# A change to a kernel

A Trainium2 kernel in raw Bass. Each change is traced through the code before it is run; then its result is given, and at the end why.

## The inputs

The reference program's inputs, by name, type and shape:

~~~text
x: float32 [32, 128, 128]
cond_512: float32 [32, 64]
itok_BxS_0_999: int32 [32, 128]
itok_BxS_0_4: int32 [32, 128]
cond_64: float32 [32, 64]
fside_Bx32_0: float32 [32, 32]
mask_BxS_ik0: int32 [32, 128]
L0_cond_k_aff_w: float32 [128, 64]
L0_cond_k_aff_b: float32 [128]
L0_cond_k_w: float32 [128, 128]
L0_cond_k_b: float32 [128]
L0_cond_o_aff_w: float32 [128, 64]
L0_cond_o_aff_b: float32 [128]
L0_cond_o_w: float32 [128, 128]
L0_cond_o_b: float32 [128]
L0_ffn_sim_matrix: float32 [128, 16]
L0_ffn_gates: float32 [16]
L0_ffn_q_proj: float32 [16, 128, 128]
L0_ffn_k_proj: float32 [16, 128, 128]
L0_ffn_v_proj: float32 [16, 128, 128]
L0_ffn_o_proj: float32 [16, 128, 128]
L1_cond_pw_g: float32 [125, 128]
L1_cond_pw_b: float32 [125, 128]
L1_cond_cp_g: float32 [5, 128]
L1_cond_cp_b: float32 [5, 128]
L1_cond_tm_g: float32 [5, 128]
L1_cond_tm_b: float32 [5, 128]
L1_cond_ms_g: float32 [3, 128]
L1_cond_ms_b: float32 [3, 128]
L1_cond_mem_W1: float32 [64, 128]
L1_cond_mem_b1: float32 [128]
L1_cond_mem_W2: float32 [128, 128]
L1_cond_mem_b2: float32 [128]
L1_cond_mem_g: float32 [128]
L1_cond_mem_be: float32 [128]
L1_cond_noi_W1: float32 [64, 128]
L1_cond_noi_b1: float32 [128]
L1_cond_noi_W2: float32 [128, 128]
L1_cond_noi_b2: float32 [128]
L1_cond_noi_g: float32 [128]
L1_cond_noi_be: float32 [128]
L1_cond_res_W1: float32 [32, 128]
L1_cond_res_b1: float32 [128]
L1_cond_res_W2: float32 [128, 128]
L1_cond_res_b2: float32 [128]
L1_cond_res_g: float32 [128]
L1_cond_res_be: float32 [128]
L1_cond_int_W1: float32 [768, 128]
L1_cond_int_b1: float32 [128]
L1_cond_int_W2: float32 [128, 128]
L1_cond_int_b2: float32 [128]
L1_cond_int_g: float32 [128]
L1_cond_int_be: float32 [128]
L1_cond_aw: float32 [6]
L1_ffn_router_w: float32 [8, 128]
L1_ffn_w_gate: float32 [8, 256, 128]
L1_ffn_w_up: float32 [8, 256, 128]
L1_ffn_w_down: float32 [8, 128, 256]
~~~

## The kernel

This version passes the check below. Parts that the changes do not touch are left out, as marked.

~~~python
from contextlib import ExitStack
import concourse.bass as bass
from concourse import mybir
F32 = mybir.dt.float32
F32R = mybir.dt.float32r
I32 = mybir.dt.int32
U32 = mybir.dt.uint32
ALU = mybir.AluOpType
ACT = mybir.ActivationFunctionType
AX = mybir.AxisListType.X
P = 128
NBATCH = 32
NTOK = NBATCH * P
TILES = 4
BLK = TILES * P
NBLK = NTOK // BLK
HEADS = 16
HD = P // HEADS
E0 = 16
E1 = 8
HID = 256
GROUP = NBLK // 2
EXPERT_ROWS = GROUP * BLK
MTILES = 2 * GROUP * BLK // P + E1 - 1
SORTED_ROWS = E1 * EXPERT_ROWS + (E1 - 1) * P
PAD_ROWS = 2 * MTILES * P
ROW = P + 2
XS_RING = 10
RES_RING = 8
RING = 3
QH = 4
LO = 32
# ... lines 33 to 38 left out
    def at(self, b, name):
        return self.sem, b * len(self.names) + self.place[name] + 1
    def up(self, b, name):
        self.n += 1
        assert self.at(b, name)[1] == self.n, (name, b, self.n)
        return self.sem, 1
class Once:
    def __init__(self, engine):
        self.engine, self.reached = engine, {}
    def wait_ge(self, sem, value):
        if value > self.reached.get(id(sem), 0):
            self.engine.wait_ge(sem, value)
            self.reached[id(sem)] = value
def view(ap, offset, dims):
    return bass.AP(ap.tensor, ap.offset + offset, [list(ap.ap[0])] + dims)
# ... lines 54 to 62 left out
def finish(*stages):
    while stages:
        stages = [stage for stage in stages if next(stage, False)]
def col(j):
    return slice(j * P, (j + 1) * P)
def tiles_of(ap):
    return ap.rearrange("p (t f) -> p t f", t=TILES)
def numbered(*stems):
    out = []
    for s in stems:
        out += [s] if isinstance(s, str) else [f"{s[0]}{k}" for k in range(s[1])]
# ... lines 74 to 80 stand in the diff
PROD = (-39, -35, -33, -32)
# ... lines 82 to 92 stand in the diff
    with ExitStack() as ctx:
        build(nc, ins, out, ctx)
def build(nc, ins, out, ctx):
    def semaphore(name):
        return ctx.enter_context(nc.semaphore(name))
    def signal(name, *steps):
        return Signal(semaphore(name), *steps)
    def whole(name, shape, dt=F32):
        return ctx.enter_context(nc.sbuf_tensor(name, shape, dt))[:]
# ... lines 102 to 104 left out
    def placed(where, layer, name, shape, dt=F32):
# ... lines 106 to 108 left out
        first = at_word.get((where, layer), 0)
# ... lines 110 to 113 left out
    def at(where, layer, name, shape, dt=F32):
        return placed(where, layer, name, shape, dt)[0]
    def several(n, where, layer, name, shape, dt=F32):
        return [at(where, layer, f"{name}{k}", shape, dt) for k in range(n)]
    bank = [ctx.enter_context(nc.psum_tensor(f"bank{k}", [P, 512], F32))[:] for k in range(8)]
    banks4 = [tiles_of(b) for b in bank]
    const = whole("const", [P, 272])
    ident, ones, iota = const[:, 0:128], const[:, 128:256], const[:, 256:272]
    sel_raw = whole("sel_raw", [LO + E0, E0])
    sel = whole("sel", [LO + E0, E0, P], F32R)
    x1 = whole("x1", [P, NBATCH, P])
    p0 = whole("p0", [P, 298])
    aw = whole("aw", [P, 6])
    p1 = whole("p1", [P, 1833])
    tabs_raw = whole("tabs_raw", [LO + 8, 3, P])
    idval = whole("idval", [LO + 8, 1])
    tok_ids = whole("tok_ids", [P, NBATCH], I32)
# ... lines 131 to 137 stand in the diff
    H, J, O = "heads", "projections", "outputs"
    wqkv = [at(J, 0, f"wqkv{h}", [P, E0, 3, P], F32R) for h in ("hi", "lo")]
    x0T = several(3, J, 0, "x0T", [P, BLK])
    lg = at(J, 0, "lg", [P, TILES, E0 + 1])
# ... lines 142 to 177 left out
    qT = several(3, O, 0, "qT", [P, BLK])
    pexp = at(O, 0, "pexp", [P, TILES, P])
    stage = [*qT, pexp.rearrange("p t s -> p (t s)")]
    v_tok = pexp
# ... lines 182 to 188 stand in the diff
    gates_rows, aw_rows, sim = p0[:, 260:276], p0[:, 276:282], p0[:, 282:298]
    demod = [norms[:, 0:32], norms[:, 32:64]]
    wff = at(J, 1, "wff", [P, E1, 2, 3 * HID], F32R)
    wff_byte = region[J]
    w_raw = nc.alloc_sbuf_tensor_at("w_raw", [P, E1, 2, 3 * HID], F32, offset=wff_byte)[:]
    W1 = p1[:, 0:768].rearrange("p (k o) -> p k o", k=6)
    W2, routerT, b2_rows = p1[:, 768:896], p1[:, 896:904], p1[:, 904:1032]
    mlp_W2 = [p1[:, 1032 + 128 * i:1160 + 128 * i] for i in range(3)]
    mlp_b2 = [p1[0:NBATCH, 1416 + 128 * i:1544 + 128 * i] for i in range(3)]
    pcol = {n: p1[:, 1800 + i:1801 + i] for i, n in enumerate(
# ... lines 199 to 201 left out
    upper, first_row, before_first = p2[:, 0:128], p2[:, 128:136], p2[:, 136:144]
# ... lines 203 to 209 left out
    mlp_o = at(H, 1, "mlp_o", [NBATCH, 3, P])
# ... lines 211 to 213 left out
    mlp_T = at(H, 1, "mlp_T", [P, 3, NBATCH])
    Wx = at(H, 1, "Wx", [P, P])
    base = at(H, 1, "base", [P, NBATCH])
    tabT = at(H, 1, "tabT", [P, 3, LO + 8])
    s1T, s1T_byte = placed(H, 1, "s1T", [P, BLK])
    tabs = [at(H, 1, "tabs_hl", [LO + 8, 4, P], F32R),
            nc.alloc_sbuf_tensor_at("tabs_tmp", [LO + 8, 4, P], F32R, offset=s1T_byte)[:]]
    bias_raw = at(H, 1, "bias_raw", [LO + 8, P])
    ids, ids_byte = zip(*(placed(H, 1, f"ids{k}", [LO + 8, BLK], I32) for k in range(2)))
    onehot = [nc.alloc_sbuf_tensor_at(f"onehot{k}", [LO + 8, BLK], F32R, offset=ids_byte[k])[:] for k in range(2)]
# ... lines 224 to 226 left out
    rstd = several(2, H, 1, "rstd", [P, 4, TILES])
    z1 = at(H, 1, "xn", [P, TILES, P])
    z2 = at(H, 1, "pn", [P, TILES, P])
    fT = several(3, H, 1, "fT", [P, BLK])
    gT = [fT[0], fT[1], at(H, 1, "gT", [P, BLK])]
    h2 = at(H, 1, "h2", [P, TILES, P])
    yT = at(H, 1, "yT", [P, BLK])
    yx = [at(H, 1, "yx0", [P, TILES, 2, ROW]), at(J, 1, "yx1", [P, TILES, 2, ROW])]
    rl = at(H, 1, "rl", [P, TILES, E1])
    top1 = at(H, 1, "top1", [P, TILES, 8])
    topi1 = at(H, 1, "topi1", [P, TILES, 8], U32)
# ... lines 238 to 244 stand in the diff
    pos = several(2, H, 1, "pos", [P, 2, TILES], U32)
    filled = at(H, 1, "filled", [P, E1])
    n_tiles = at(H, 1, "n_tiles", [1, E1], I32)
    tile_sum = at(H, 1, "tile_sum", [1, E1 + 1, E1])
# ... lines 249 to 264 left out
    sorted_rows = [nc.dram_tensor(f"sorted{k}", (SORTED_ROWS, ROW), F32, kind="Internal").ap() for k in range(2)]
    planes = nc.dram_tensor("planes", (PAD_ROWS + 2 * NTOK, P), F32, kind="Internal").ap()
    loaded = {n: semaphore("ld_" + n) for n in ("const", "p64", "p0", "sel", "x1", "p1", "tabs", "idval", "tok",
                                                "pm64", "pm32", "p2")}
# ... lines 269 to 274 left out
    rows_written = [semaphore(f"rows_written{k}") for k in range(NBLK)]
# ... lines 276 to 297 left out
    route_act = signal("route_act", "square", "exp", "hi", "wT")
    route_pe = signal("route_pe", "logits", "turned")
    route_dve = signal("route_dve", *numbered(
# ... lines 301 to 308 left out
    qk_ready = signal("qk_ready", "q", "k")
    attn_act = signal("attn_act", *numbered(("q", 3), ("p", 4), "pT", "vT", "hi"))
# ... lines 311 to 317 stand in the diff
                                            ("n", 9), ("z", 3), "base", ("t", 6), "bias", ("hi", 4),
                                            ("tmp", 4), ("lo", 4), "marks", "filled"))
    cond_act = signal("cond_act", *numbered(("h", 3), ("T", 3)))
    tab_zeroed = signal("tab_zeroed", "tabT")
    ff_hi, ff_lo_dve, ff_lo = signal("ff_hi", "w"), signal("ff_lo_dve", "w"), signal("ff_lo", "w")
    norm_dve = signal("norm_dve", *["n1" + n for n in NORM], *["n2" + n for n in NORM])
    norm_act = signal("norm_act", *numbered(("n1z", 4), ("n2z", 4)))
    pn_pool = signal("pn_pool", "scaled", "shifted")
    feat_pe = signal("feat_pe", "t1", "t2", "tab2", "tab1", "t0", "tab0", "mixed", "h2")
    feat_act = signal("feat_act", *numbered("f1", "f2", "f0", ("s", 4)))
# ... lines 328 to 334 stand in the diff
                                            "before", "places", "place", "filled", "pos"))
    weights_dve = signal("weights_dve", "w0", "w1")
    map_dve = signal("map_dve", "counts", "tiles", "reset", "sum", "first", "reached", "expert", "starts", "start",
# ... lines 338 to 355 left out
    def cond_due(g, offset, stage_of):
        return stage_of(COND_AT.index(g - offset)) if g - offset in COND_AT else iter(())
    def tile_at(g, offset):
        for group, first in enumerate(TILES_AT):
            if 0 <= g - offset - first < MTILES:
                return MTILES * group + g - offset - first
        return -1
# ... lines 363 to 370 stand in the diff
        return choice_bank(b)[:, 64 + E1 * first:64 + E1 * last]
    def z_used(n):
# ... lines 373 to 396 left out
    def _(e):
        w = Once(e)
        def turn(dst, src):
            return e.transpose(dst, src, ident)
# ... lines 401 to 436 left out
        def logits(b):
# ... lines 438 to 441 left out
            for j in range(TILES):
                e.matmul(bank[7][:, 32 * j:32 * j + E0], x0[:, col(j)], sn, start=True, stop=True)
                i = e.matmul(bank[7][:, 32 * j + E0:32 * j + E0 + 1], x0sq[:, col(j)], ones[:, 0:1], start=True,
                             stop=True)
            i.then_inc(*route_pe.up(b, "logits"))
        def weights_turned(b):
# ... lines 448 to 453 stand in the diff
        def spread(n):
            b, k = divmod(n, E0)
            w.wait_ge(*setup_dve.at(0, "sel"))
            w.wait_ge(*route_act.at(b, "wT"))
            if n >= 1:
                w.wait_ge(*z_made.at(n - 1, "z"))
            e.matmul(bank[3], sel[:, k, :], wT[b % 2], start=True, stop=True).then_inc(
# ... lines 461 to 471 left out
        def project_lo(n):
            k = n % E0
            w.wait_ge(*z_split.at(n, "z"))
            for i in range(3):
                ins_ = e.matmul(bank[i], wqkv[0][:, k, i, :], zl[n % RING], start=False, stop=k == E0 - 1)
                if k == E0 - 1 and i < 2:
                    ins_.then_inc(*qk_ready.up(n // E0, ("q", "k")[i]))
            ins_.then_inc(*projected.up(n, "z"))
        def scores(b):
# ... lines 481 to 486 stand in the diff
        def p_turned(b):
            w.wait_ge(*attn_act.at(b, "p3"))
# ... lines 489 to 501 left out
        def project_out(b, k):
            j, four = k // 4, k % 4
            es = slice(4 * four, 4 * four + 4)
            ob = bank[4 + k % 2]
            w.wait_ge(*weight_lo.at(len(w_parts) - 1, "w"))
            w.wait_ge(*attn_dve.at(b, "lo"))
            if b > 0 or k > 1:
                n = 16 * b + k - 2
                w.wait_ge(*out_act.at(n // 16, f"e{4 * (n % 16) + 3}"))
            hi, lo = oh[b % 2][:, col(j)], ol[b % 2][:, col(j)]
            e.matmul(ob, hi, wo[0][:, es, :], start=True, stop=False)
# ... lines 513 to 519 stand in the diff
                ins_ = e.matmul(bank[7][:, 32 * i:32 * i + 32], wt, s, start=True, stop=True)
            ins_.then_inc(*cond_pe.up(0, "first"))
        def cond_second():
            w.wait_ge(*cond_act.at(0, "h2"))
            for i in range(3):
                ins_ = e.matmul(bank[7][0:NBATCH, 128 * i:128 * i + 128], mlp_h[:, i, :], mlp_W2[i], start=True,
                                stop=True)
# ... lines 527 to 550 stand in the diff
            i.then_inc(*feat_pe.up(b, "t1"))
        def turned_2(b):
            w.wait_ge(*feat_act.at(b, "f1"))
            w.wait_ge(*out_dve.at(b, "whole3"))
# ... lines 555 to 557 left out
        def turned_0(b):
# ... lines 559 to 562 left out
            i.then_inc(*feat_pe.up(b, "t0"))
        def table(b, k):
            w.wait_ge(*cond_dve.at(0, "lo3"))
            w.wait_ge(*feat_dve.at(b, "onehot"))
# ... lines 567 to 602 stand in the diff
            i.then_inc(*y_pe.up(b, "router"))
# ... lines 604 to 618 stand in the diff
        def tile_turned(t):
            w.wait_ge(xs_loaded[t % XS_RING], 16 * (t // XS_RING + 1))
# ... lines 621 to 623 left out
            turn(bank[0][:, 0:P], xs[t % XS_RING][:, 0:P]).then_inc(*xs_turned.up(t, "t"))
# ... lines 625 to 668 left out
        for g in range(FIRST, END):
# ... lines 670 to 685 left out
                project_out(out_block, out_step)
            if 0 <= g < NZ0:
# ... lines 688 to 702 stand in the diff
                tile_turned(t)
# ... lines 704 to 710 left out
            if t >= 0:
# ... lines 712 to 719 stand in the diff
            cond_due(g, TAB, lambda b: table(b, 2))
# ... lines 721 to 727 stand in the diff
        def rsqrt(sig, r, name, x, a, y):
            e.tensor_scalar(y.bitcast(I32), x.bitcast(I32), -0.5, float(RSQRT_SEED), ALU.mult, ALU.add).then_inc(
# ... lines 730 to 872 left out
            e.tensor_tensor(R[1], across(iota, E0), bc(r[4], E0), ALU.is_equal).then_inc(*s.up(b, "first"))
            e.tensor_tensor(R[2], across(iota, E0), bc(r[5], E0), ALU.is_equal).then_inc(*s.up(b, "second"))
# ... lines 875 to 877 left out
            e.tensor_tensor(R[1], R[1], R[2], ALU.add).then_inc(*s.up(b, "both"))
# ... lines 879 to 916 left out
            e.tensor_scalar(sm[:, 1, :], sm[:, 0, :], -P ** -0.5, None, ALU.mult).then_inc(*attn_dve.up(b, "scale"))
# ... lines 918 to 926 left out
        def values_lo(b):
            w.wait_ge(*attn_act.at(b, "hi"))
            if b > 1:
                w.wait_ge(*out_pe.at(b - 2, "g15"))
            e.tensor_tensor(ol[b % 2], bank[6], oh[b % 2].bitcast(F32), ALU.subtract).then_inc(
# ... lines 932 to 947 stand in the diff
            for k in range(6):
                e.tensor_scalar(W1[:, k, :], W1[:, k, :], aw[:, k:k + 1], None, ALU.mult).then_inc(
                    *cond_dve.up(0, f"w{k}"))
        def cond_sum():
            w.wait_ge(*outs_pe.at(NBLK - 1, "outs"))
            w.wait_ge(*cond_dve.at(0, "w5"))
            e.tensor_tensor(Wx, W1[:, 2, :], W1[:, 3, :], ALU.add).then_inc(*cond_dve.up(0, "wx0"))
            w.wait_ge(*cond_dve.at(0, "wx0"))
            e.tensor_tensor(Wx, Wx, W1[:, 4, :], ALU.add).then_inc(*cond_dve.up(0, "wx"))
        def cond_norm():
# ... lines 958 to 969 left out
            e.tensor_scalar(mlp_var[:, 0, :], mlp_mv[:, :, 1], 1e-5, None, ALU.add).then_inc(*s.up(0, "eps"))
            w.wait_ge(*s.at(0, "eps"))
            rsqrt(s, 0, "n", mlp_var[:, 0, :], *(mlp_var[:, 1 + i, :] for i in range(2)))
            for i in range(3):
                e.tensor_scalar(mlp_o[:, i, :], mlp_o[:, i, :], mlp_mv[:, i, 0:1], mlp_var[:, 0, i:i + 1],
                                ALU.subtract, ALU.mult).then_inc(*s.up(0, f"z{i}"))
# ... lines 976 to 982 stand in the diff
                for o in (0, LO):
                    e.tensor_copy(tabT[:, k, o + at_:o + at_ + width], src).then_inc(*s.up(0, f"t{n}"))
                    n += 1
# ... lines 986 to 992 stand in the diff
            for k in range(4):
                e.tensor_copy(tabs[0][:, k, :], raws[k]).then_inc(*s.up(0, f"hi{k}"))
            for k in range(4):
                e.tensor_copy(tabs[1][:, k, :], raws[k]).then_inc(*s.up(0, f"tmp{k}"))
            w.wait_ge(*s.at(0, "tmp3"))
# ... lines 998 to 1005 stand in the diff
            w.wait_ge(*ff_hi.at(n, "w"))
            e.tensor_tensor(lo, raw, hi.bitcast(F32), ALU.subtract).then_inc(*ff_lo_dve.up(n // 2, "w"))
            yield True
        def norm(s, b, pre, src, sets):
            st, mv, nr = stats[sets], mean_var[sets], rstd[sets]
            v, a, y = (nr[:, i, :] for i in range(3))
            for j in range(TILES):
                e.bn_stats(st[:, j, :], src[:, j, :]).then_inc(*s.up(b, f"{pre}bn{j}"))
                yield True
            w.wait_ge(*s.at(b, f"{pre}bn3"))
            for j in range(TILES):
                e.bn_aggr(mv[:, j, :], st[:, j, :]).then_inc(*s.up(b, f"{pre}ag{j}"))
                yield True
            w.wait_ge(*s.at(b, f"{pre}ag3"))
            e.tensor_scalar(v, mv[:, :, 1], 1e-5, None, ALU.add).then_inc(*s.up(b, f"{pre}eps"))
            yield True
            w.wait_ge(*s.at(b, f"{pre}eps"))
            e.tensor_scalar(y.bitcast(I32), v.bitcast(I32), -0.5, float(RSQRT_SEED), ALU.mult, ALU.add).then_inc(
                *s.up(b, f"{pre}seed"))
            yield True
            w.wait_ge(*s.at(b, f"{pre}seed"))
            for k in range(3):
                e.scalar_tensor_tensor(out=a, in0=y, scalar=-0.5, in1=y, op0=ALU.mult, op1=ALU.mult).then_inc(
                    *s.up(b, f"{pre}a{k}"))
                yield True
                w.wait_ge(*s.at(b, f"{pre}a{k}"))
                e.tensor_tensor(a, a, v, ALU.mult).then_inc(*s.up(b, f"{pre}b{k}"))
                yield True
                w.wait_ge(*s.at(b, f"{pre}b{k}"))
                e.scalar_tensor_tensor(out=y, in0=a, scalar=1.5, in1=y, op0=ALU.add, op1=ALU.mult).then_inc(
                    *s.up(b, f"{pre}y{k}"))
                yield True
                w.wait_ge(*s.at(b, f"{pre}y{k}"))
            e.scalar_tensor_tensor(out=nr[:, 3, :], in0=mv[:, :, 0], scalar=-1.0, in1=y, op0=ALU.mult,
                                   op1=ALU.mult).then_inc(*s.up(b, f"{pre}shift"))
            yield True
# ... lines 1042 to 1057 left out
        def table_scaled(b, k):
# ... lines 1059 to 1061 left out
            if k == 2 and b > 0:
                w.wait_ge(*feat_pe.at(b - 1, "mixed"))
            if k == 1:
                w.wait_ge(*feat_dve.at(b, "g2"))
            e.tensor_tensor(gT[k], f, bank[7], ALU.mult).then_inc(*feat_dve.up(b, f"g{k}"))
            yield True
        def norm_out(b):
# ... lines 1069 to 1075 stand in the diff
            if b > 0:
                w.wait_ge(*s.at(b - 1, "filled"))
# ... lines 1078 to 1099 left out
            if b > 0:
                w.wait_ge(*y_pe.at(b - 1, "rank"))
            e.tensor_tensor(marks[:, 0:TILES, :], chosen[:, 0, :, :], chosen[:, 1, :, :], ALU.add).then_inc(
                *s.up(b, "marks"))
            yield True
        def choice_weights(b):
            s, to = weights_dve, yx[b % 2]
# ... lines 1107 to 1113 stand in the diff
            e.tensor_scalar(to[:, :, 1, P + 1], r1[:, 1, :], -0.5, 0.5, ALU.mult, ALU.add).then_inc(*s.up(b, "w1"))
            yield True
        def place(b):
            s = pick_dve
            w.wait_ge(*cond_dve.at(0, "filled"))
# ... lines 1119 to 1139 left out
            e.tensor_copy(pos[b % 2], pos_f).then_inc(*s.up(b, "pos"))
# ... lines 1141 to 1157 left out
            e.tensor_reduce(tile_first, tile_sum, AX, ALU.add).then_inc(*s.up(group, "first"))
# ... lines 1159 to 1224 left out
        for g in range(FIRST, END):
# ... lines 1226 to 1249 left out
            due(g, WEIGH, weigh)
            if g == AW:
# ... lines 1252 to 1262 stand in the diff
            choice, placing = cond_due(g, CHOOSE, choose), cond_due(g, PLACE, place)
            weave(tile_due(g, 0, tile_rest), (norm_3, 5), (norm_1, 5), (choice, 6))
# ... lines 1265 to 1271 stand in the diff
            for group in range(2):
                if g == COND_AT[GROUP * group + GROUP - 1] + PLACE:
                    finish(map_tiles(group))
# ... lines 1275 to 1283 left out
    def _(e):
# ... lines 1285 to 1410 left out
        def values_hi(b):
# ... lines 1412 to 1414 left out
            e.activation(oh[b % 2], bank[6], ACT.Copy).then_inc(*attn_act.up(b, "hi"))
        def weigh_out(b, k):
            j, four = k // 4, k % 4
            ob = bank[4 + k % 2]
# ... lines 1419 to 1429 stand in the diff
            w.wait_ge(loaded["p1"], 16)
            w.wait_ge(*outs_pe.at(NBLK - 1, "outs"))
            for i in range(3):
                e.activation(mlp_h[:, i, :], bank[7][:, 32 * i:32 * i + 32], ACT.Silu,
                             bias=pcol[f"b1_{i}"]).then_inc(*cond_act.up(0, f"h{i}"))
# ... lines 1435 to 1441 stand in the diff
            w.wait_ge(ff_loaded[n], 16)
            e.activation(hi, raw, ACT.Copy).then_inc(*ff_hi.up(n, "w"))
        def normalised_x(b):
# ... lines 1445 to 1448 left out
            for j in range(TILES):
                e.activation(z1[:, j, :], x1[:, TILES * b + j, :], ACT.Identity, scale=rstd[0][:, 2, j:j + 1],
                             bias=rstd[0][:, 3, j:j + 1]).then_inc(*norm_act.up(b, f"n1z{j}"))
        def normalised_pn(b):
            w.wait_ge(*norm_dve.at(b, "n2shift"))
            for j in range(TILES):
                e.activation(z2[:, j, :], z2[:, j, :], ACT.Identity, scale=rstd[0][:, 2, j:j + 1],
                             bias=rstd[0][:, 3, j:j + 1]).then_inc(*norm_act.up(b, f"n2z{j}"))
        def normalised_out(b):
            w.wait_ge(*norm3_dve.at(b, "shift"))
# ... lines 1459 to 1465 stand in the diff
            if b > 0:
                w.wait_ge(*feat_pe.at(b - 1, "mixed"))
            e.activation(fT[1], bank[7], ACT.Copy).then_inc(*feat_act.up(b, "f1"))
        def features_0(b):
            w.wait_ge(*feat_pe.at(b, "t0"))
            e.activation(fT[0], bank[7], ACT.Copy).then_inc(*feat_act.up(b, "f0"))
        def features_2(b):
            w.wait_ge(*feat_pe.at(b, "t2"))
            e.activation(fT[2], bank[7], ACT.Copy).then_inc(*feat_act.up(b, "f2"))
        def mlp_in(b):
            w.wait_ge(*cond_dve.at(0, "lo3"))
            w.wait_ge(*feat_pe.at(b, "mixed"))
            if b > 0:
# ... lines 1479 to 1491 stand in the diff
            if b > 0:
                w.wait_ge(*weights_dve.at(b - 1, "w1"))
            e.activation(r1[:, 1, :], r1[:, 0, :], ACT.Tanh, scale=0.5).then_inc(*y_act.up(b, "tanh"))
        def rows_copied(b):
# ... lines 1496 to 1505 stand in the diff
                w.wait_ge(*gated.at(t - 2, "t"))
            e.activation(xh[t % 2], bank[0][:, 0:P], ACT.Copy).then_inc(*xs_hi.up(t, "t"))
# ... lines 1508 to 1517 left out
        def result(t):
# ... lines 1519 to 1521 left out
            e.activation(res[t % RES_RING], bank[4][:, 0:P], ACT.Copy, bias=0.0,
                         scale=xs[t % XS_RING][:, P + 1:P + 2]).then_inc(*weighed.up(t, "t"))
        setup()
        setup_exp()
        for g in range(FIRST, END):
# ... lines 1527 to 1544 left out
            due(g, MIRROR, mirror)
            due(g, EXP, exponents)
# ... lines 1547 to 1555 stand in the diff
            t = tile_at(g, 0)
            if t >= 0:
# ... lines 1558 to 1570 left out
            cond_due(g, Z1, normalised_x)
            cond_due(g, YT, y_out)
            cond_due(g, F1, features_1)
# ... lines 1574 to 1580 stand in the diff
        def weight(c):
            which, first, width = w_parts[c]
            hi, lo = (h[:, first:first + width] for h in w_flat[which])
            w.wait_ge(*weight_hi.at(c, "w"))
            e.tensor_tensor(lo, stage[c % 4][:, 0:width], hi.bitcast(F32), ALU.subtract).then_inc(
# ... lines 1586 to 1597 left out
                *z_split.up(n, "z"))
# ... lines 1599 to 1609 stand in the diff
        def pathway(b):
            w.wait_ge(*norm_act.at(b, "n1z3"))
            w.wait_ge(pw_loaded[b], 16 * TILES)
            if b > 0:
                w.wait_ge(*feat_pe.at(b - 1, "t0"))
            e.tensor_tensor(z2, z1, pw[:, :, 0:P], ALU.mult).then_inc(*pn_pool.up(b, "scaled"))
            w.wait_ge(*pn_pool.at(b, "scaled"))
            e.tensor_tensor(z2, z2, pw[:, :, P:2 * P], ALU.add).then_inc(*pn_pool.up(b, "shifted"))
        def rows(b):
# ... lines 1619 to 1638 stand in the diff
            e.tensor_tensor(lo, raw, hi.bitcast(F32), ALU.subtract).then_inc(*ff_lo.up(n // 2, "w"))
        def spread_results(t):
# ... lines 1641 to 1647 left out
        for g in range(FIRST, END):
# ... lines 1649 to 1653 left out
            if b >= 0:
                for n in (2 * k, 2 * k + 1):
                    if not av_on_dve(b, n):
# ... lines 1657 to 1671 stand in the diff
    def _(e):
        w = Once(e)
# ... lines 1674 to 1677 left out
        def load_weight(c):
            which, first, width = w_parts[c]
# ... lines 1680 to 1796 left out
    tabs = np.zeros((LO + 8, 3, P), np.float32)
# ... lines 1798 to 1836 left out
~~~

## The check

Each version is built for the chip and then run in the instruction-level simulator with its race detector on. The run must end, and the outputs must be finite and agree with the reference within bounds. A version can fail by a data race, a semaphore race, a deadlock, NaN or inf, wrong values, a read of memory that it has not written, or a refusal by the build. The simulator fills memory that was never written with NaN and refuses most reads of bytes that still belong to an earlier tile.

## Change 1, to the kernel above

~~~diff
--- before.py
+++ after.py
@@ -74,7 +74,8 @@
     return out
 NORM = ["bn0", "bn1", "bn2", "bn3", "ag0", "ag1", "ag2", "ag3", "eps", "seed",
         "a0", "b0", "y0", "a1", "b1", "y1", "a2", "b2", "y2", "shift"]
-OUT_STEPS = [step for j in range(TILES) for step in (f"r{2 * j}", f"half{j}", f"r{2 * j + 1}", f"whole{j}")]
+OUT_STEPS = [step for j in range(TILES) for step in (f"half{j}", f"whole{j}")]
+TERM_STEPS = [step for j in range(TILES) for step in [f"x{j}"] + [f"e{E0 * j + n}" for n in range(E0)]]
 XS, KEYS, TURNED, MIRROR, TOP, EXP, VALS, TOTAL, O_TURNED, OUTS, SQUARE, LOGITS = (
     -45, -42, -41, -30, -29, -28, -25, -20, -16, -15, -14, -13)
 UNIT, BEST, MASK, GATE_EXP, WEIGH, W_HI, SPLIT, WT = -12, -11, -10, -9, -8, -7, -6, -5
@@ -82,11 +83,11 @@
 SUM = (-37, -33, -32, -31)
 QT, SCORES, SOFT, PT, W_OUT, VT, PV, V_SPLIT, PROJ_OUT = 16, 17, 18, 19, 20, 20, 21, 22, 23
 WSPLIT = -40
-STATS1, Z1, PN, F1, F2, STATS2, TAB, Z2, F0, TAB0, MIX, H2, STATS3, Z3, YT, ROUTER, CHOOSE, RANK, PLACE, SORT = (
-    0, 1, 2, 2, 3, 4, 4, 5, 6, 7, 8, 9, 10, 11, 12, 13, 14, 15, 16, 17)
-COND_AT = (116, 124, 132, 140, 148, 157, 166, 175)
-AW, MLP, PARTS = 40, 108, 129
-TILES_AT = (161, 200)
+STATS1, Z1, PN, F1, F2, STATS2, TAB, Z2, F0, TAB0, MIX, H2, STATS3, Z3, YT, ROWS, COPIES, ROUTER, CHOOSE, RANK, PLACE, SORT = (
+    0, 1, 2, 2, 3, 4, 4, 5, 6, 7, 8, 9, 10, 11, 12, 13, 14, 15, 15, 16, 16, 18)
+COND_AT = (110, 118, 126, 134, 144, 152, 160, 168)
+AW, MLP, PARTS = 40, 100, 129
+TILES_AT = (158, 197)
 ADD_A, ADD_B = 14, MTILES + 4
 FIRST, END = XS, TILES_AT[1] + MTILES + 8
 def build_program(nc, ins, out):
@@ -131,7 +132,7 @@
     z = [whole(f"z{k}", [P, BLK]) for k in range(3)]
     zh = [whole(f"zh{k}", [P, BLK], F32R) for k in range(RING)]
     zl = [whole(f"zl{k}", [P, BLK], F32R) for k in range(RING)]
-    terms = [whole(f"terms{k}", [P, P, E0 // 2]) for k in range(2)]
+    terms = [whole(f"terms{k}", [P, P, E0 // 2 + 1]) for k in range(2)]
     wT = [whole(f"wT{k}", [LO + E0, BLK], F32R) for k in range(2)]
     style = whole("style", [P, 2, NBATCH])
     norms = whole("norms", [P, 80])
@@ -182,7 +183,6 @@
     oh = several(2, O, 0, "oh", [P, BLK], F32R)
     ol = several(2, O, 0, "ol", [P, BLK], F32R)
     sm = at(O, 0, "sm", [P, 4, TILES])
-    part = several(2, O, 0, "part", [P, P])
     w_out = several(2, O, 0, "w_out", [P, TILES, E0])
     kwT, owT = p0[:, 0:128], p0[:, 128:256]
     k_aff_b, k_b, o_aff_b, o_b = (p0[:, 256 + i:257 + i] for i in range(4))
@@ -238,7 +238,8 @@
     r1 = at(H, 1, "r1", [P, 2, TILES])
     pick = at(H, 1, "pick", [P, 2, TILES])
     chosen = at(H, 1, "chosen", [P, 2, TILES, E1])
-    marks = at(H, 1, "marks", [P, TILES + 1, E1])
+    marks = at(H, 1, "marks", [P, TILES + 1, E1], F32R)
+    upper_r, ones_r = several(2, H, 1, "tri", [P, P], F32R)
     before = at(H, 1, "before", [P, TILES, E1])
     places = at(H, 1, "places", [P, 2, TILES, E1])
     pos_f = at(H, 1, "pos_f", [P, 2, TILES])
@@ -311,7 +312,7 @@
     attn_pe = signal("attn_pe", "scores", "p_turned", "v_turned", "values")
     attn_dve = signal("attn_dve", "max", "scale", "inv", "w_out", "lo")
     out_pe = signal("out_pe", *numbered(("g", 16)))
-    out_act = signal("out_act", *numbered(("e", 64)))
+    out_act = signal("out_act", *TERM_STEPS)
     out_dve = signal("out_dve", *OUT_STEPS)
     cond_pe = signal("cond_pe", "first", "second", "turned", "base", "bias")
     cond_dve = signal("cond_dve", *numbered(("w", 6), "wx0", "wx", ("o", 3), ("bn", 3), ("ag", 3), "eps", "seed",
@@ -328,7 +329,7 @@
     feat_dve = signal("feat_dve", "onehot", "g2", "g1", "g0")
     norm3_dve = signal("norm3_dve", *NORM)
     norm3_act = signal("norm3_act", *numbered(("z", 4)))
-    y_pe = signal("y_pe", "turned", "router", "rows", "rank")
+    y_pe = signal("y_pe", "turned", "rows", "router", "rank")
     y_act = signal("y_act", "y", "first", "second", "tanh")
     rows_pool = signal("rows_pool", "dest")
     pick_dve = signal("pick_dve", *numbered("rl", ("top", 4), ("idx", 4), "diff", "pick", "chosen", "marks",
@@ -363,8 +364,12 @@
     def tile_due(g, offset, stage_of):
         t = tile_at(g, offset)
         return stage_of(t) if t >= 0 else iter(())
+    def mix_bank(b):
+        return bank[7] if b < 2 else bank[1] if b < 5 else bank[5]
+    def y_bank(b):
+        return bank[3 if b else 6]
     def choice_bank(b):
-        return bank[0][:, P:] if b < GROUP else bank[5]
+        return y_bank(b)
     def logits_of(b):
         return choice_bank(b)[:, 0:TILES * E1].rearrange("p (t n) -> p t n", t=TILES)
     def ranks_of(b, first, last):
@@ -448,6 +453,8 @@
             w.wait_ge(*route_dve.at(b, "lo"))
             if b + 2 < NBLK:
                 w.wait_ge(*keys_act.at(b + 2, "kd1"))
+            elif b == NBLK - 1:
+                w.wait_ge(*cond_dve.at(0, "o2"))
             for j in range(TILES):
                 i = turn(bank[7][0:LO + E0, col(j)], whl[b % 2][:, j, :])
             i.then_inc(*route_pe.up(b, "turned"))
@@ -481,6 +488,10 @@
             w.wait_ge(*attn_act.at(b, "q2"))
             if b > 0:
                 w.wait_ge(*attn_dve.at(b - 1, "lo"))
+            if b == NBLK - 2:
+                w.wait_ge(*cond_dve.at(0, "bias"))
+            elif b == NBLK - 1:
+                w.wait_ge(*pick_dve.at(0, "filled"))
             for j in range(TILES):
                 i = e.matmul(bank[6][:, col(j)], qT[0][:, col(j)], qT[1][:, col(j)], start=True, stop=True)
             i.then_inc(*attn_pe.up(b, "scores"))
@@ -513,7 +524,7 @@
             e.matmul(ob, hi, wo[1][:, es, :], start=False, stop=False)
             e.matmul(ob, lo, wo[0][:, es, :], start=False, stop=True).then_inc(*out_pe.up(b, f"g{k}"))
         def cond_first():
-            w.wait_ge(*route_act.at(NBLK - 1, "wT"))
+            w.wait_ge(*route_dve.at(NBLK - 1, "lg"))
             w.wait_ge(loaded["pm64"], 16)
             w.wait_ge(loaded["pm32"], 16)
             for i, (wt, s) in enumerate(cond_in):
@@ -527,24 +538,25 @@
             ins_.then_inc(*cond_pe.up(0, "second"))
         def cond_turned():
             w.wait_ge(*cond_dve.at(0, "z2"))
+            w.wait_ge(*attn_dve.at(NBLK - 3, "lo"))
             for i in range(3):
-                ins_ = e.transpose(bank[7][:, 32 * i:32 * i + 32], mlp_o[:, i, :], ident[0:NBATCH, 0:NBATCH])
+                ins_ = e.transpose(bank[6][:, 32 * i:32 * i + 32], mlp_o[:, i, :], ident[0:NBATCH, 0:NBATCH])
             ins_.then_inc(*cond_pe.up(0, "turned"))
         def cond_base():
             w.wait_ge(*cond_act.at(0, "T2"))
             for i in range(3):
-                ins_ = e.matmul(bank[7][:, 0:NBATCH], W1[:, 2 + i, :], mlp_T[:, i, :], start=i == 0, stop=i == 2)
+                ins_ = e.matmul(bank[6][:, 0:NBATCH], W1[:, 2 + i, :], mlp_T[:, i, :], start=i == 0, stop=i == 2)
             ins_.then_inc(*cond_pe.up(0, "base"))
         def cond_bias():
             w.wait_ge(*cond_dve.at(0, "t5"))
             for k, i in enumerate((0, 1, 5)):
-                ins_ = e.matmul(bank[7][0:LO + 8, 128:256], tabT[:, k, :], W1[:, i, :], start=k == 0, stop=k == 2)
+                ins_ = e.matmul(bank[6][0:LO + 8, 128:256], tabT[:, k, :], W1[:, i, :], start=k == 0, stop=k == 2)
             ins_.then_inc(*cond_pe.up(0, "bias"))
         def turned_1(b):
             if b > 0:
                 w.wait_ge(*feat_act.at(b - 1, "s3"))
             else:
-                w.wait_ge(*cond_dve.at(0, "bias"))
+                w.wait_ge(*route_act.at(NBLK - 1, "wT"))
             w.wait_ge(*norm_act.at(b, "n1z3"))
             for j in range(TILES):
                 i = turn(bank[7][:, col(j)], z1[:, j, :])
@@ -567,36 +579,64 @@
             w.wait_ge(*{2: feat_act.at(b, "f2"), 1: feat_dve.at(b, "g2"), 0: feat_act.at(b, "f0")}[k])
             e.matmul(bank[7], tabs[0][:, k, :], onehot[b % 2], start=True, stop=True).then_inc(
                 *feat_pe.up(b, f"tab{k}"))
-        def mix(b):
+        def mix_begin(b):
+            if b < 2:
+                w.wait_ge(*feat_dve.at(b, "g0"))
+            elif b == 2:
+                w.wait_ge(*attn_act.at(NBLK - 1, "q1"))
+            elif b == 5:
+                w.wait_ge(*out_act.at(NBLK - 1, "e63"))
+            elif b > 0:
+                w.wait_ge(*feat_act.at(b - 1, "s3"))
+            w.wait_ge(*cond_dve.at(0, "lo3"))
+            w.wait_ge(*feat_dve.at(b, "onehot"))
+            e.matmul(mix_bank(b), tabs[0][:, 3, :], onehot[b % 2], start=True, stop=False)
+        def mix_x(b):
+            w.wait_ge(*cond_dve.at(0, "wx"))
+            w.wait_ge(*feat_act.at(b, "f2"))
+            e.matmul(mix_bank(b), Wx, fT[2], start=False, stop=False)
+        def mix_scale(b):
+            w.wait_ge(*feat_dve.at(b, "g2"))
+            e.matmul(mix_bank(b), W1[:, 5, :], gT[2], start=False, stop=False)
+        def mix_time(b):
+            w.wait_ge(*feat_dve.at(b, "g1"))
+            e.matmul(mix_bank(b), W1[:, 1, :], gT[1], start=False, stop=False)
+        def mix_end(b):
             w.wait_ge(*feat_dve.at(b, "g0"))
-            e.matmul(bank[7], tabs[0][:, 3, :], onehot[b % 2], start=True, stop=False)
-            e.matmul(bank[7], Wx, fT[2], start=False, stop=False)
-            e.matmul(bank[7], W1[:, 5, :], gT[2], start=False, stop=False)
-            e.matmul(bank[7], W1[:, 1, :], gT[1], start=False, stop=False)
-            e.matmul(bank[7], W1[:, 0, :], gT[0], start=False, stop=True).then_inc(*feat_pe.up(b, "mixed"))
+            e.matmul(mix_bank(b), W1[:, 0, :], gT[0], start=False, stop=True).then_inc(*feat_pe.up(b, "mixed"))
+        def mix_due(g):
+            for b, first in enumerate(COND_AT):
+                k = g - first
+                if k == (MIX if b < 2 else F2):
+                    mix_begin(b)
+                if k == (MIX if b < 2 else F2 + 1):
+                    mix_x(b)
+                if k == (MIX if b < 2 else F0):
+                    mix_scale(b)
+                if k == (MIX if b < 2 else TAB0):
+                    mix_time(b)
+                if k == MIX:
+                    mix_end(b)
         def second(b):
             if b > 0:
-                w.wait_ge(*y_act.at(b - 1, "second"))
+                w.wait_ge(*pick_dve.at(b - 1, "filled"))
             else:
+                w.wait_ge(*attn_dve.at(NBLK - 2, "lo"))
+            if b == 1:
                 w.wait_ge(*z_made.at(NZ0 - 1, "z"))
-            e.matmul(banks4[3], ones[0:1, :], b2_rows[0:1, :].unsqueeze(1).broadcast_to([1, TILES, P]), start=True,
+            e.matmul(tiles_of(y_bank(b)), ones[0:1, :], b2_rows[0:1, :].unsqueeze(1).broadcast_to([1, TILES, P]), start=True,
                      stop=False)
             w.wait_ge(*feat_act.at(b, "s3"))
             for j in range(TILES):
-                i = e.matmul(bank[3][:, col(j)], s1T[:, col(j)], W2, start=False, stop=j == TILES - 1)
+                i = e.matmul(y_bank(b)[:, col(j)], s1T[:, col(j)], W2, start=False, stop=j == TILES - 1)
             i.then_inc(*feat_pe.up(b, "h2"))
         def y_turned(b):
             w.wait_ge(*norm3_act.at(b, "z3"))
             for j in range(TILES):
-                i = turn(bank[3][:, col(j)], h2[:, j, :])
+                i = turn(y_bank(b)[:, col(j)], h2[:, j, :])
             i.then_inc(*y_pe.up(b, "turned"))
         def router(b):
-            if b == 0:
-                w.wait_ge(*attn_act.at(NBLK - 1, "q0"))
-            else:
-                w.wait_ge(*pick_dve.at(b - 1, "filled"))
-            if b == GROUP:
-                w.wait_ge(*out_act.at(NBLK - 1, "e63"))
+            w.wait_ge(*y_act.at(b, "second"))
             w.wait_ge(*y_act.at(b, "y"))
             for j in range(TILES):
                 i = e.matmul(choice_bank(b)[:, E1 * j:E1 * (j + 1)], yT[:, col(j)], routerT, start=True, stop=True)
@@ -604,15 +644,15 @@
         def rows_turned(b):
             w.wait_ge(*y_act.at(b, "y"))
             for j in range(TILES):
-                i = turn(bank[3][:, col(j)], yT[:, col(j)])
+                i = turn(y_bank(b)[:, col(j)], yT[:, col(j)])
             i.then_inc(*y_pe.up(b, "rows"))
         def rank(b):
             w.wait_ge(loaded["p2"], 16)
             w.wait_ge(*cond_dve.at(0, "marks"))
             w.wait_ge(*pick_dve.at(b, "marks"))
-            e.matmul(ranks_of(b, 0, TILES + 1), upper, marks, start=True, stop=False)
-            for j in range(TILES):
-                i = e.matmul(ranks_of(b, j + 1, TILES + 1), ones,
+            e.matmul(ranks_of(b, 0, TILES + 1), upper_r, marks, start=True, stop=False)
+            for j in range(TILES):
+                i = e.matmul(ranks_of(b, j + 1, TILES + 1), ones_r,
                              marks[:, j, :].unsqueeze(1).broadcast_to([P, TILES - j, E1]), start=False,
                              stop=j == TILES - 1)
             i.then_inc(*y_pe.up(b, "rank"))
@@ -688,15 +728,15 @@
                 project_lo(g)
             if 0 <= g + 4 < NZ0:
                 spread(g + 4)
-            if g == MLP:
+            if g == MLP + 1:
                 cond_first()
-            if g == MLP + 2:
+            if g == MLP + 3:
                 cond_second()
-            if g == MLP + 5:
+            if g == MLP + 6:
                 cond_turned()
-            if g == MLP + 6:
+            if g == MLP + 7:
                 cond_base()
-            if g == MLP + 8:
+            if g == MLP + 9:
                 cond_bias()
             t = tile_at(g, 0)
             if t >= 0:
@@ -712,8 +752,8 @@
                 tile_down(t)
             cond_due(g, H2, second)
             cond_due(g, YT, y_turned)
+            cond_due(g, ROWS, rows_turned)
             cond_due(g, ROUTER, router)
-            cond_due(g, ROUTER, rows_turned)
             cond_due(g, RANK, rank)
             cond_due(g, F1, turned_1)
             cond_due(g, F2, turned_2)
@@ -721,7 +761,7 @@
             cond_due(g, TAB + 1, lambda b: table(b, 1))
             cond_due(g, F0, turned_0)
             cond_due(g, TAB0, lambda b: table(b, 0))
-            cond_due(g, MIX, mix)
+            mix_due(g)
     @block.vector
     def _(e):
         w = Once(e)
@@ -932,16 +972,14 @@
                 *attn_dve.up(b, "lo"))
         def add_out(b, i):
             j, half = i // 2, i % 2
-            x_j = x1[:, TILES * b + j, :]
-            w.wait_ge(loaded["x1"], 16)
             w.wait_ge(*out_act.at(b, f"e{8 * i + 7}"))
-            if b > 0 or i > 1:
-                w.wait_ge(*out_dve.at(*((b, ("half", "whole")[half] + str(j - 1)) if j else
-                                        (b - 1, ("half3", "whole3")[half]))))
-            e.tensor_reduce(part[half], terms[half], AX, ALU.add).then_inc(*out_dve.up(b, f"r{i}"))
-            w.wait_ge(*out_dve.at(b, f"r{i}"))
-            e.tensor_tensor(x_j, x_j, part[half], ALU.add).then_inc(
-                *out_dve.up(b, ("half", "whole")[half] + str(j)))
+            if half == 0:
+                if j > 0 or b > 0:
+                    w.wait_ge(*(out_dve.at(b, f"whole{j - 1}") if j else out_dve.at(b - 1, "whole3")))
+                e.tensor_reduce(terms[1][:, :, E0 // 2], terms[0], AX, ALU.add).then_inc(*out_dve.up(b, f"half{j}"))
+            else:
+                w.wait_ge(*out_dve.at(b, f"half{j}"))
+                e.tensor_reduce(x1[:, TILES * b + j, :], terms[1], AX, ALU.add).then_inc(*out_dve.up(b, f"whole{j}"))
         def cond_weights():
             w.wait_ge(loaded["p1"], 16)
             w.wait_ge(*setup_dve.at(0, "aw"))
@@ -976,7 +1014,7 @@
         def cond_base():
             s = cond_dve
             w.wait_ge(*cond_pe.at(0, "base"))
-            e.tensor_scalar(base, bank[7][:, 0:NBATCH], pcol["int_b1"], None, ALU.add).then_inc(*s.up(0, "base"))
+            e.tensor_scalar(base, bank[6][:, 0:NBATCH], pcol["int_b1"], None, ALU.add).then_inc(*s.up(0, "base"))
             w.wait_ge(*tab_zeroed.at(0, "tabT"))
             n = 0
             for k, (src, at_, width) in enumerate(((cp_bT, 0, 5), (tm_bT, 0, 5), (ms_bT, 5, 3))):
@@ -986,7 +1024,7 @@
         def cond_tables():
             s = cond_dve
             w.wait_ge(*cond_pe.at(0, "bias"))
-            e.tensor_copy(bias_raw, bank[7][0:LO + 8, 128:256]).then_inc(*s.up(0, "bias"))
+            e.tensor_copy(bias_raw, bank[6][0:LO + 8, 128:256]).then_inc(*s.up(0, "bias"))
             w.wait_ge(*s.at(0, "bias"))
             w.wait_ge(loaded["tabs"], 16)
             raws = [tabs_raw[:, k, :] for k in range(3)] + [bias_raw]
@@ -998,8 +1036,10 @@
             for k in range(4):
                 e.tensor_tensor(tabs[0][LO:LO + 8, k, :], raws[k][LO:LO + 8, :],
                                 tabs[1][LO:LO + 8, k, :].bitcast(F32), ALU.subtract).then_inc(*s.up(0, f"lo{k}"))
-            e.memset(marks, 0.0).then_inc(*s.up(0, "marks"))
             w.wait_ge(loaded["p2"], 16)
+            e.tensor_copy(ones_r, ones)
+            e.tensor_copy(upper_r, upper)
+            e.tensor_scalar(marks[:, TILES, :], iota[:, 0:E1], 0.0, None, ALU.mult).then_inc(*s.up(0, "marks"))
             e.tensor_copy(filled, first_row).then_inc(*s.up(0, "filled"))
         def split_part(n):
             raw, hi, lo = part1(n)
@@ -1069,7 +1109,7 @@
             w.wait_ge(*feat_pe.at(b, "h2"))
             if b > 0:
                 w.wait_ge(*norm3_act.at(b - 1, "z3"))
-            yield from norm(norm3_dve, b, "", banks4[3], 1)
+            yield from norm(norm3_dve, b, "", tiles_of(y_bank(b)), 1)
         def choose(b):
             s = pick_dve
             w.wait_ge(*y_pe.at(b, "router"))
@@ -1107,7 +1147,7 @@
             w.wait_ge(*y_act.at(b, "tanh"))
             if b > 1:
                 w.wait_ge(rows_written[b - 2], 16 * 2 * TILES)
-            else:
+            elif b == 1:
                 w.wait_ge(*projected.at(NZ0 - 1, "z"))
             e.tensor_scalar(to[:, :, 0, P + 1], r1[:, 1, :], 0.5, 0.5, ALU.mult, ALU.add).then_inc(*s.up(b, "w0"))
             yield True
@@ -1252,11 +1292,11 @@
                 cond_weights()
             if g == MLP + 1:
                 cond_sum()
-            if g == MLP + 3:
+            if g == MLP + 4:
                 cond_norm()
-            if g == MLP + 7:
+            if g == MLP + 8:
                 cond_base()
-            if g == MLP + 9:
+            if g == MLP + 10:
                 cond_tables()
             norm_3, norm_2, norm_1 = cond_due(g, STATS3, norm_out), cond_due(g, STATS2, norm_pn), cond_due(
                 g, STATS1, norm_x)
@@ -1265,7 +1305,7 @@
             weave(tile_due(g, 0, tile_dest), (norm_3, 2), (norm_1, 2), (choice, 2))
             weave(tile_due(g, 1, hide), (norm_3, 5), (norm_1, 5), (norm_2, 5), (choice, 6), (placing, 2))
             weave(tile_due(g, 2, hidden_rest), (norm_3, 5), (norm_1, 5), (norm_2, 5), (choice, 6), (placing, 2))
-            finish(placing, choice, norm_3, norm_2, norm_1, cond_due(g, PLACE, choice_weights))
+            finish(norm_3, norm_2, norm_1, choice, cond_due(g, PLACE + 1, choice_weights), placing)
             finish(cond_due(g, F1, one_hot), cond_due(g, TAB, lambda b: table_scaled(b, 2)),
                    cond_due(g, TAB + 1, lambda b: table_scaled(b, 1)),
                    cond_due(g, TAB0, lambda b: table_scaled(b, 0)))
@@ -1419,11 +1459,15 @@
             w.wait_ge(*attn_dve.at(b, "w_out"))
             if b > 0 or k > 3:
                 n = 8 * b + k // 2 - 2
-                w.wait_ge(*out_dve.at(n // 8, f"r{n % 8}"))
+                w.wait_ge(*out_dve.at(n // 8, ("half", "whole")[n % 2] + str(n % 8 // 2)))
+            if four == 0:
+                w.wait_ge(loaded["x1"], 16)
+                e.activation(terms[0][:, :, E0 // 2], x1[:, TILES * b + j, :], ACT.Copy).then_inc(
+                    *out_act.up(b, f"x{j}"))
             w.wait_ge(*out_pe.at(b, f"g{k}"))
             for i in range(4):
                 n = 4 * four + i
-                e.activation(view(terms[four // 2], n % 8, [[E0 // 2, P]]), ob[:, col(i)], ACT.Copy, bias=0.0,
+                e.activation(terms[four // 2][:, :, n % 8], ob[:, col(i)], ACT.Copy, bias=0.0,
                              scale=w_out[b % 2][:, j, n:n + 1]).then_inc(*out_act.up(b, f"e{4 * k + i}"))
         def cond_hidden():
             w.wait_ge(*cond_pe.at(0, "first"))
@@ -1435,7 +1479,7 @@
         def cond_copied():
             w.wait_ge(*cond_pe.at(0, "turned"))
             for i in range(3):
-                e.activation(mlp_T[:, i, :], bank[7][:, 32 * i:32 * i + 32], ACT.Identity, scale=pcol[f"g_{i}"],
+                e.activation(mlp_T[:, i, :], bank[6][:, 32 * i:32 * i + 32], ACT.Identity, scale=pcol[f"g_{i}"],
                              bias=pcol[f"be_{i}"]).then_inc(*cond_act.up(0, f"T{i}"))
         def weight1(n):
             raw, hi, _ = part1(n)
@@ -1459,7 +1503,7 @@
             if b > 0:
                 w.wait_ge(*y_pe.at(b - 1, "turned"))
             for j in range(TILES):
-                e.activation(h2[:, j, :], bank[3][:, col(j)], ACT.Identity, scale=rstd[1][:, 2, j:j + 1],
+                e.activation(h2[:, j, :], y_bank(b)[:, col(j)], ACT.Identity, scale=rstd[1][:, 2, j:j + 1],
                              bias=rstd[1][:, 3, j:j + 1]).then_inc(*norm3_act.up(b, f"z{j}"))
         def features_1(b):
             w.wait_ge(*feat_pe.at(b, "t1"))
@@ -1479,13 +1523,13 @@
                 w.wait_ge(*feat_pe.at(b - 1, "h2"))
             for j in range(TILES):
                 c = TILES * b + j
-                e.activation(s1T[:, col(j)], bank[7][:, col(j)], ACT.Silu, bias=base[:, c:c + 1]).then_inc(
+                e.activation(s1T[:, col(j)], mix_bank(b)[:, col(j)], ACT.Silu, bias=base[:, c:c + 1]).then_inc(
                     *feat_act.up(b, f"s{j}"))
         def y_out(b):
             w.wait_ge(*y_pe.at(b, "turned"))
             if b > 0:
                 w.wait_ge(*y_pe.at(b - 1, "rows"))
-            e.activation(yT, bank[3], ACT.Identity, scale=pcol["int_g"], bias=pcol["int_be"]).then_inc(
+            e.activation(yT, y_bank(b), ACT.Identity, scale=pcol["int_g"], bias=pcol["int_be"]).then_inc(
                 *y_act.up(b, "y"))
         def choice_tanh(b):
             w.wait_ge(*pick_dve.at(b, "diff"))
@@ -1496,10 +1540,10 @@
             w.wait_ge(*y_pe.at(b, "rows"))
             if b > 1:
                 w.wait_ge(rows_written[b - 2], 16 * 2 * TILES)
-            else:
+            elif b == 1:
                 w.wait_ge(*projected.at(NZ0 - 1, "z"))
             for k, step in enumerate(("first", "second")):
-                e.activation(yx[b % 2][:, :, k, 0:P], banks4[3], ACT.Copy).then_inc(*y_act.up(b, step))
+                e.activation(yx[b % 2][:, :, k, 0:P], tiles_of(y_bank(b)), ACT.Copy).then_inc(*y_act.up(b, step))
         def tile_rounded(t):
             w.wait_ge(*xs_turned.at(t, "t"))
             if t > 1:
@@ -1547,9 +1591,9 @@
             b, k = block_at(g, PROJ_OUT, 16)
             if b >= 0:
                 weigh_out(b, k)
-            if g == MLP + 1:
+            if g == MLP + 2:
                 cond_hidden()
-            if g == MLP + 5:
+            if g == MLP + 6:
                 cond_copied()
             if 0 <= g - PARTS < E1:
                 weight1(g - PARTS)
@@ -1574,7 +1618,7 @@
             cond_due(g, F2, features_2)
             cond_due(g, F0, features_0)
             cond_due(g, MIX, mlp_in)
-            cond_due(g, ROUTER, rows_copied)
+            cond_due(g, COPIES, rows_copied)
     @block.gpsimd
     def _(e):
         w = Once(e)
@@ -1599,11 +1643,11 @@
         def tables_zeroed():
             w.wait_ge(*outs_pe.at(NBLK - 1, "outs"))
             e.memset(tabT, 0.0).then_inc(*tab_zeroed.up(0, "tabT"))
-        def fetch(b):
+        def fetch(b, half):
             w.wait_ge(loaded["tok"], 16)
             if b > 0:
                 w.wait_ge(*pn_pool.at(b - 1, "shifted"))
-            for j in range(TILES):
+            for j in (2 * half, 2 * half + 1):
                 c = TILES * b + j
                 e.indirect_dma_start(pw[:, j, :], None, ins["pw"], bass.IndirectOffsetOnAxis(
                     ap=tok_ids[:, c:c + 1].bitcast(U32), axis=0)).then_inc(pw_loaded[b], 16)
@@ -1619,20 +1663,19 @@
             w.wait_ge(loaded["p2"], 16)
             if b > 1:
                 w.wait_ge(rows_written[b - 2], 16 * 2 * TILES)
-            else:
+            elif b == 1:
                 w.wait_ge(*projected.at(NZ0 - 1, "z"))
             e.tensor_copy(yx[b % 2][:, :, :, P], dest_rows[:, 2 * TILES * b:2 * TILES * (b + 1)].rearrange(
                 "p (t k) -> p t k", k=2)).then_inc(*rows_pool.up(b, "dest"))
-        def sort(b):
+        def sort(b, j):
             w.wait_ge(rows_zeroed[b // GROUP], 16)
             w.wait_ge(*rows_pool.at(b, "dest"))
             w.wait_ge(*y_act.at(b, "second"))
             w.wait_ge(*pick_dve.at(b, "pos"))
             w.wait_ge(*weights_dve.at(b, "w1"))
-            for j in range(TILES):
-                for k in range(2):
-                    e.indirect_dma_start(sorted_rows[b // GROUP], bass.IndirectOffsetOnAxis(
-                        ap=pos[b % 2][:, k, j:j + 1], axis=0), yx[b % 2][:, j, k, :], None).then_inc(rows_written[b], 16)
+            for k in range(2):
+                e.indirect_dma_start(sorted_rows[b // GROUP], bass.IndirectOffsetOnAxis(
+                    ap=pos[b % 2][:, k, j:j + 1], axis=0), yx[b % 2][:, j, k, :], None).then_inc(rows_written[b], 16)
         def split_part(n):
             raw, hi, lo = part1(n)
             w.wait_ge(*ff_hi.at(n, "w"))
@@ -1657,15 +1700,18 @@
                         av_product(b, n)
             if g == MLP:
                 tables_zeroed()
-                fetch(0)
+                fetch(0, 0)
+                fetch(0, 1)
+            cond_due(g, PN, pathway)
+            cond_due(g, CHOOSE, rows)
+            for j in range(TILES):
+                cond_due(g, SORT + j, lambda b: sort(b, j))
+            for half in range(2):
+                if g - PN - 1 - half in COND_AT[:-1]:
+                    fetch(COND_AT.index(g - PN - 1 - half) + 1, half)
             t = tile_at(g, 4)
             if t >= 0:
                 spread_results(t)
-            cond_due(g, PN, pathway)
-            cond_due(g, CHOOSE, rows)
-            cond_due(g, SORT, sort)
-            if g - PN - 1 in COND_AT[:-1]:
-                fetch(COND_AT.index(g - PN - 1) + 1)
             if 0 <= g - PARTS < E1 and (g - PARTS) % 2 == 1:
                 split_part(g - PARTS)
     @block.sync
~~~

### Trace

1. The diff, hunk by hunk.
- Names: `OUT_STEPS` drops r0 to r7. `TERM_STEPS` adds x0 to x3.
- Schedule: ROWS 13, COPIES 14, ROUTER and CHOOSE 15, RANK and PLACE 16, SORT 18. `COND_AT` starts at 110, MLP is 100 and TILES_AT is (158, 197).
- SBUF: `terms` becomes [P, P, 9], `part` goes, `marks` becomes F32R, and `upper_r` and `ones_r` are new in H.
- PSUM: `mix_bank` is 7, 1 or 5. `y_bank` is 6 or 3 and also serves as choice bank. The conditioning transposes, base and bias move from bank 7 to 6.
- PE: new waits in `weights_turned`, `scores`, `cond_first`, `cond_turned`, `turned_1`, `second` and `router`. `mix` is split into five parts, and rows come before router.
- DVE: `add_out` has two reduces, `cond_tables` has new copies, and the `finish` order changes.
- ACT: x is copied into `terms[0]`, and copies come at 14.
- Pool: fetch is split in two and sort in four. The `projected` wait applies only to b == 1.

2. `terms`, signal order. ACT issues x0, e0 to e15, x1, e16 and so on, which is `TERM_STEPS`. DVE issues half0, whole0 and so on, which is `OUT_STEPS`. Each `up` matches.

3. `terms`, reuse. At b=0, k=4, n is 0 and ACT waits for half0 before x1 and e16 enter `terms[0]`. At k=6, n=1 gives whole0 before `terms[1]` is refilled. At b=7, k=0, n=54 gives half3 of block 6. Column 8 of `terms[1]` is written by half j only after whole j-1. Whole j waits for half j and e15, then sums 8 terms plus column 8, which holds x plus 8 terms. The sum is complete. ACT's columns 0 to 7 and DVE's column 8 are disjoint bytes. ACT reads tile j of x1 before whole j overwrites it, since half j waits for e7 after x.

4. Bank 7 around the conditioning MLP. `logits(7)` falls at 112-13=99. `cond_first` at 101 waits for route_dve(7,"lg"), taken as the logits copy; its line is left out. ACT reads at 102, `cond_second` at 103 waits for h2, and DVE's "o" reads come at 104. `weights_turned(7)` at 107 waits for `cond_dve.at(0, "o2")`. `turned_1(0)` at 112 waits for route_act(7,"wT"). No pair is open here.

5. Bank 6. Could the conditioning overlap attention? Block 5's lo is at 80+22=102; `cond_turned` at 106 waits for it. `cond_bias` is issued at 109 and read at 110, and `scores(6)` at 113 waits for "bias". Block 6's lo is at 118; `second(0)` at 119 waits for `attn_dve.at(NBLK - 2, "lo")`. Block 0 uses bank 6 for h2, turned, rows, router and rank, until "filled" at 110+16=126. `scores(7)` at 129 waits for it. The order is closed and cannot cycle.

6. Within one `y_bank`: y_turned waits for z3, rows wait for y, router waits for "second", rank waits for "marks", and the next `second` waits for "filled". `second(1)` at 127 also waits for z_made(NZ0-1), which frees bank 3 from spreading. y_pe's order turned, rows, router, rank matches 12, 13, 15, 16. With a gap of 8 between blocks, the next "turned" comes at 20.

7. Mix banks. For b=0 and 1 all parts are issued at MIX after g0. For b=2, `mix_begin` at 129 waits for attn_act(7,"q1"), issued at 128; bank 1 held a projection and is copied out by then (the copy is left out). b=3 and 4 wait for the previous s3. b=5 at 155 waits for e63, issued about 150. Could tiles from 158 overwrite bank 1 under block 4's silu? PE already waited for feat_act(4,"s3") in `second(4)` at 153, so later PE writes follow it. The open group sees one start and one stop: k = 3, 4, 6, 7, 8. Table products in bank 7 do not touch another bank's bits; the Trainium skill on PSUM limits the clear to the bank written.

8. Operands of the early mix parts. `mix_x` at 4 waits for f2, `mix_scale` at 6 for g2, `mix_time` at 7 for g1, and the end for g0. fT[1] and gT[2] are rewritten only after the previous "mixed". fT[2] and fT[0] follow PE transposes issued after it, and the skill's TensorE page says matmuls complete in order.

9. Same-step dependencies. Choose now falls in the same step as router, and place as rank, and both are woven ahead of DVE's `hidden_rest` of `tile_due(g, 2)`. Does PE, before router, wait for something DVE does later in step g? If `tile_down` took offset 2 it would wait on `hidden_rest` and close a cycle. Its offset is on left-out lines. Pool spreads results at offset 4 and DVE's rest is at offset 2, which fits a down at 3, reading the step before. The printed PE waits (second, y_turned, rows, router, rank) all name steps g-1 or earlier. No cycle is shown.

10. F32R operands. `marks` is written by a DVE add and by `iota * 0`, both with F32R output. `ones_r` and `upper_r` come from `tensor_copy` after `loaded["p2"]`. Zeros and ones are exact, so ranks keep their values. The two copies carry no increment; the "marks" op after them does. The Trainium skill calls VectorE's queue strict FIFO and says an op does not start until the pipe empties, except between unheld instructions. Whether the later increment covers those copies thus rests on in-order completion within one engine. Over a hundred ordered DVE instructions also lie between them and `rank(0)` at 126, and `rank` waits for pick_dve(0,"marks"), a much later DVE increment.

11. yx and the dropped wait. yx0 lies in H, whose layer-0 users end with "outs"; Pool waited for that in `tables_zeroed`, ACT in `cond_hidden` and DVE in `cond_sum`. yx1 lies in J over `x0T`, and b == 1 keeps projected(NZ0-1). For b > 1, rows_written(b-2) is waited for, with all 8 increments of 16.

12. Pool. fetch halves 0 and 1 come at PN+1 and PN+2 and together give 64 = 16*TILES. Sort's parts at 18 to 21 give 8 DMAs, 128. Block 3 ends at 134+21=155 before tiles at 158, and block 7 at 189 before 197. The lambda over `j` is called at once, so late binding does no harm. map_tiles(1) at 184 runs earlier against group 0's tiles; its waits are left out.

13. Space: terms grow by 1024 bytes per partition, H gains 1024, O loses 1024. The total cannot be formed.

14. Weighing. No fault follows from the printed lines. The riskiest new accesses are block 0's use of bank 6 between attention blocks 6 and 7, closed by `w.wait_ge(*pick_dve.at(0, "filled"))` in `scores`, and the same-step router and choose, whose tile neighbours are unseen. The increment-less DVE copies are a smaller doubt. The forecast is that the version passes.

Verdict before the run: it passes the check (chance of passing: 75 in 100).

### Result

The version passed the check. It also gave the right result on a Trainium2 chip.

## Why change 1 passed

A near version failed with a data race:

~~~text
PsumBankConflict: PSUM bank conflict (core 0): PE WRITE(bank7) and the earlier DVE READ(bank7) both use PSUM bank 7, partitions 0-31, and nothing orders them: the earlier instruction is DVE instruction #939 and engine PE is only synchronized with DVE instructions through #938.
Prior Instruction I-10305 : DVE TensorTensor wait:S[feat_pe]>=14 out=[dt.float32@fT0_l1_136_set:[[512, 128], [1, 512]]] in=[dt.float32@fT0_l1_136_set:[[512, 128], [1, 512]], dt.float32@bank7_set:[[512, 128], [1, 512]]] op=AluOpType.mult  update:S[feat_dve]++1
[cut]
~~~

From that version to this one:

~~~diff
--- before.py
+++ after.py
@@ -86,7 +86,7 @@
 STATS1, Z1, PN, F1, F2, STATS2, TAB, Z2, F0, TAB0, MIX, H2, STATS3, Z3, YT, ROWS, COPIES, ROUTER, CHOOSE, RANK, PLACE, SORT = (
     0, 1, 2, 2, 3, 4, 4, 5, 6, 7, 8, 9, 10, 11, 12, 13, 14, 15, 15, 16, 16, 18)
-COND_AT = (110, 118, 126, 134, 142, 150, 158, 166)
+COND_AT = (110, 118, 126, 134, 144, 152, 160, 168)
 AW, MLP, PARTS = 40, 100, 129
-TILES_AT = (156, 195)
+TILES_AT = (158, 197)
 ADD_A, ADD_B = 14, MTILES + 4
 FIRST, END = XS, TILES_AT[1] + MTILES + 8
@@ -581,5 +581,7 @@
                 *feat_pe.up(b, f"tab{k}"))
         def mix_begin(b):
-            if b == 2:
+            if b < 2:
+                w.wait_ge(*feat_dve.at(b, "g0"))
+            elif b == 2:
                 w.wait_ge(*attn_act.at(NBLK - 1, "q1"))
             elif b == 5:
@@ -1522,5 +1524,5 @@
             for j in range(TILES):
                 c = TILES * b + j
-                e.activation(s1T[:, col(j)], bank[7][:, col(j)], ACT.Silu, bias=base[:, c:c + 1]).then_inc(
+                e.activation(s1T[:, col(j)], mix_bank(b)[:, col(j)], ACT.Silu, bias=base[:, c:c + 1]).then_inc(
                     *feat_act.up(b, f"s{j}"))
         def y_out(b):
~~~

The easiest place to break is `mix_begin(b)` for blocks 0 and 1. There `mix_bank(b)` is bank 7, and DVE reads the same bank in `e.tensor_tensor(gT[k], f, bank[7], ALU.mult)`. The opening matmul with `start=True` overwrites that bank, so PE must first wait for the last such read, which signals "g0". The line `w.wait_ge(*feat_dve.at(b, "g0"))` under `if b < 2:` does this.

The near version lacks that branch. Its message names a DVE multiply into `fT0` that waits for `feat_pe` at 14. With eight steps per block and "tab0" sixth, 8 + 6 = 14 is block 1's g0 product. For block 1 the near version's `mix_begin` waits for `feat_act.at(b - 1, "s3")`, which concerns block 0, for `cond_dve.at(0, "lo3")` and for block 1's "onehot", none of which covers the g0 product. The other lines that differ shift the schedule and let `mlp_in` read `mix_bank(b)`, which for block 1 is bank 7 in both versions, so they do not supply this order. PE had seen DVE #938 but not the read, #939. `mix_end` does wait for g0, but four matmuls too late.

From block 2 on, the sum goes to bank 1 or 5, so opening it early cannot meet the bank 7 products.

The rule comes from the message, and the Trainium skill's PSUM page agrees: two engines on one bank and quadrant must be ordered. The rule comes into play at block 1; why block 1 and not block 0 was reported is not shown by the printed lines.

The trace in hindsight. The forecast was right. Step 7 decided it: blocks 0 and 1 issue every mix part at MIX "after g0", the order the near version lacks for block 1. It did not quote the wait, and step 14 ranked other accesses as riskier. Recounted: `mix_begin(2)` at 126+3=129, e63 at 112+23+15=150, `scores(7)` at 129, block 7's last sort at 189.

Step 9 guessed the offset of `tile_down`; steps 4 and 7 leaned on unseen copies, and step 12 on unseen `map_tiles` waits. The pass settles for the check the same-step cycle, the space total and the `ones_r` and `upper_r` copies without increments. The chip run gave the right result, but does not prove those copies ordered on every schedule.

To carry over. When one accumulation is split into early parts and some blocks still share a bank with another engine's reads, check that the first matmul of the group, not only the last, waits for the last read of that bank.
